# A change to a kernel

A Trainium2 kernel in raw Bass. Each change is traced through the code before it is run; then its result is given, and at the end why.

## The inputs

From the reference program:

~~~python
kernel_name = 'mk_gnn_resnorm_d4_gnn_r8_476dd4'
~~~

The reference program's inputs, by name, type and shape:

~~~text
x: float32 [12500, 32]
src: int32 [400000]
dst: int32 [400000]
edge_attr_2: float32 [400000, 2]
edge_attr_32: float32 [400000, 32]
edge_type_4: int32 [400000]
L0_gnn_W1: float32 [32, 64]
L0_gnn_b1: float32 [64]
L0_gnn_W2: float32 [64, 32]
L0_gnn_b2: float32 [32]
L0_gnn_Wg: float32 [32, 32]
L0_gnn_bg: float32 [32]
L1_gnn_weight: float32 [9, 32, 32]
L1_gnn_root_w: float32 [32, 32]
L1_gnn_root_b: float32 [32]
L2_gnn_w1_W: float32 [32, 32]
L2_gnn_w1_b: float32 [32]
L2_gnn_w2_W: float32 [32, 32]
L2_gnn_w2_b: float32 [32]
L2_gnn_a: float32 [1, 32]
L3_gnn_W1: float32 [96, 64]
L3_gnn_b1: float32 [64]
L3_gnn_W2: float32 [64, 32]
L3_gnn_b2: float32 [32]
~~~

## The kernel

This version passes the check below. Parts that the changes do not touch are left out, as marked.

~~~python
from contextlib import ExitStack
import concourse.bass as bass
from concourse import mybir
F32 = mybir.dt.float32
I32 = mybir.dt.int32
BF16 = mybir.dt.bfloat16
ALU = mybir.AluOpType
ACT = mybir.ActivationFunctionType
AX = mybir.AxisListType
N, E, D, H = 12500, 400000, 32, 64
P = 128
EPP = E // P
NP, NJ = 125, 100
T = 25
SLOTS = 5
LOOPS = EPP // (T * SLOTS)
T1 = 5
LOOPS1 = EPP // (T1 * SLOTS)
K1 = 9
HOT_PREP, HOT_GCN = 5, 2
GJ = 4
EARLY = 12
AT_EARLY = (SLOTS - 1) * T
LANES = 4
ENC = 5
CHUNKS = 5
CJ = NJ // CHUNKS
LEAD, ROOT_AT = 2, 3
GROUPS = CJ // GJ
BIG = 1e38
MAGIC = 12582912.0
EPS = 1e-5
def repeat(eng, count, start=0):
    def build(body):
        if start == 0:
            body(0)
        with eng.Fori(max(start, 1), count) as i:
            body(i)
    return build
def wait(eng, sem, value):
    if not isinstance(value, int) or value > 0:
        eng.wait_ge(sem, value)
def nth_use(i, b, ring):
    k = b % ring
    return k, i * len(range(k, SLOTS, ring)) + b // ring
class Chain:
    def __init__(self, eng, sem):
        self.eng, self.sem, self.n, self.base = eng, sem, 0, None
    def __call__(self, ins):
        ins.then_inc(self.sem, 1)
        self.n += 1
        self.eng.wait_ge(self.sem, self.n if self.base is None else self.base + self.n)
    def loop(self, i, per_iteration):
        if self.base is None:
            self.start = self.n
        self.n, self.per = 0, per_iteration
        self.base = i * per_iteration + self.start
    def end_loop(self, iterations):
        assert self.n == self.per, (self.n, self.per)
        self.n, self.base = self.start + iterations * self.per, None
class Pools:
    live = []
    def __init__(self, nc, stack, tag):
        self.nc, self.stack, self.tag = nc, stack, tag
    def sb(self, name, shape, dt=F32):
        return self.stack.enter_context(self.nc.sbuf_tensor(f"{self.tag}_{name}", shape, dt))
    def ps(self, name, shape):
        return self.stack.enter_context(self.nc.psum_tensor(f"{self.tag}_{name}", shape, F32))
    def sem(self, name):
        self.live.append(self.nc.alloc_semaphore(name=f"{self.tag}_{name}"))
        return self.live[-1]
    def sems(self, name, n=SLOTS):
        return [self.sem(f"{name}{k}") for k in range(n)]
def clear_semaphores(nc):
    nc.clear_and_free_semaphores(Pools.live)
    nc.all_engine_barrier()
    Pools.live.clear()
def by_partition(ap, parts=P):
    return ap.rearrange("(p t) f -> p t f", p=parts)
def spread(ap, shape):
    return ap.to_broadcast(shape)
def stage_indices(act, src, idx, idx_ready, gathered, tiles, loops):
    @repeat(act, loops)
    def _(i):
        for b in range(SLOTS):
            wait(act, gathered[b], i * (16 * tiles))
            act.activation(idx[:, b, :], src[:, bass.ds(i * (SLOTS * tiles) + b * tiles, tiles)],
                           ACT.Copy).then_inc(idx_ready[b], 1)
def stage_ahead(act, g, idx, idx_ready, tiles, i, b):
    act.activation(idx[:, b, :], g.src[:, bass.ds(i * (SLOTS * tiles) + b * tiles, tiles)],
                   ACT.Copy).then_inc(idx_ready[b], 1)
def gather_rows(pool, table, rows, idx, idx_ready, slot_free, gathered, tiles, loops, early=0):
    @repeat(pool, loops)
    def _(i):
        for b in range(SLOTS):
            wait(pool, idx_ready[b], i + 1)
            pool.nop(nofuse=True)
            wait(pool, slot_free[b], i)
            pool.nop(nofuse=True)
            for t in range(early if b == SLOTS - 1 else 0, tiles):
                pool.indirect_dma_start(
                    rows[:, b, t, :], None, table, bass.IndirectOffsetOnAxis(ap=idx[:, b, t:t + 1], axis=0)
                ).then_inc(gathered[b], 16)
def store_running(sp, running, run_rows, scanned, stored, loops):
    @repeat(sp, loops)
    def _(i):
        for b in range(SLOTS):
            wait(sp, scanned[b], i + 1)
            sp.dma_start(run_rows[:, bass.ds(i * (SLOTS * T) + b * T, T), :], running[:, b]).then_inc(stored[b], 16)
def finish_stores(sp, stored, loops):
    for b in range(SLOTS):
        sp.wait_ge(stored[b], 16 * loops)
def layer_norm(dve, chain, g, cols, tmp, var_ok, std_ok, n, done):
    wide = [NP, CJ, D]
    x, mean, var = g.x[:, cols, :], g.stat[:, 0, cols], g.stat[:, 1, cols]
    chain(dve.tensor_reduce(mean, x, AX.X, ALU.add))
    chain(dve.tensor_scalar(mean, mean, 1.0 / D, None, ALU.mult))
    chain(dve.tensor_tensor(x, x, spread(g.stat[:, 0, cols, None], wide), ALU.subtract))
    chain(dve.tensor_tensor(tmp[:, cols, 0:D], x, x, ALU.mult))
    chain(dve.tensor_reduce(var, tmp[:, cols, 0:D], AX.X, ALU.add))
    dve.tensor_scalar(var, var, 1.0 / D, EPS, ALU.mult, ALU.add).then_inc(var_ok, 1)
    dve.wait_ge(std_ok, n + 1)
    chain(dve.reciprocal(var, var))
    dve.tensor_tensor(x, x, spread(g.stat[:, 1, cols, None], wide), ALU.mult).then_inc(done, 1)
class Linear:
    def __init__(self, terms, width):
        self.terms, self.width, self.wide = terms, width, width * GJ > 512
def node_phase(nc, g, tag, run_rows, rows, before, linear, take, after, finish=None, table=None, sends=(),
               root_first=None, place=None):
    with ExitStack() as stack:
        m = Pools(nc, stack, tag)
        fetched, row_sent = m.sems("fetched", CHUNKS), m.sems("row_sent", 2)
        (link, made, var_ok, std_ok, normed, finished, staged, turned_ps, turned_sb, product, taken, taken_act,
         sent, root_in, root, placed, half, half_taken) = (m.sem(n) for n in (
             "link made var_ok std_ok normed finished staged turned_ps turned_sb product taken taken_act "
             "sent root_in root placed half half_taken").split())
        kinds = [k for k in (linear, table and table[0]) if k]
        nt = max([len(k.terms) for k in kinds], default=1)
        if kinds:
            stage, turned = m.sb("stage", [NP, 2, nt, GJ * D]), m.sb("turned", [P, 2, nt, NP])
            turn_ps, small_ps = m.ps("turn_ps", [P, 2, 512]), m.ps("small_ps", [NP, 2, 512])
        if table:
            row_stage = m.sb("row_stage", [NP, 2, GJ, table[1].shape[1]])
        if table and table[0].wide:
            wide_ps = m.ps("wide_ps", [NP, GJ, 512])
        lead = LEAD if table and table[0].wide else 0
        turns = []
        for c in range(CHUNKS):
            turns += [(c - 1, table[0], range(lead))] if lead and c else []
            turns += [(c, linear, range(GROUPS))] if linear else []
            turns += [(c - 1, table[0], range(lead, GROUPS))] if table and c else []
        turns += [(CHUNKS - 1, table[0], range(GROUPS))] if table else []
        jobs = [(c, k, u) for c, k, groups in turns for u in groups]
        def batch(c, kind):
            return [n for n, (c_, k, _) in enumerate(jobs) if c_ == c and k is kind]
        def cols_of(n):
            c, _, u = jobs[n]
            return slice(c * CJ + u * GJ, c * CJ + (u + 1) * GJ)
        def before_of(n, wide):
            return sum(1 for _, k, _ in jobs[:n] if k.wide == wide)
        def result(n):
            k = jobs[n][1]
            if k.wide:
                return wide_ps[:, :, 0:k.width]
            return small_ps[:, before_of(n, False) % 2, 0:GJ * k.width].rearrange("p (q w) -> p q w", q=GJ)
        def table_number(n):
            return sum(1 for _, k, _ in jobs[:n] if table and k is table[0])
        with nc.Block() as block:
            @block.gpsimd
            def _(pool):
                for c in range(CHUNKS):
                    for j in range(c * CJ, (c + 1) * CJ):
                        pool.indirect_dma_start(rows[:, j, :], None, run_rows, bass.IndirectOffsetOnAxis(
                            ap=g.end_idx[:, j:j + 1], axis=0)).then_inc(fetched[c], 16)
                if place is not None:
                    for c in range(CHUNKS):
                        pool.wait_ge(normed, c + 1)
                        for j in range(c * CJ, (c + 1) * CJ):
                            pool.indirect_dma_start(
                                place, bass.IndirectOffsetOnAxis(ap=g.start_idx[:, j:j + 1], axis=0),
                                g.x[:, j, :], None).then_inc(placed, 16)
                    pool.wait_ge(placed, 16 * NJ)
            @block.scalar
            def _(act):
                if root_first:
                    act.wait_ge(root_in, 1)
                    act.activation(root_first, root_first, ACT.Sqrt).then_inc(root, 1)
                def put(n):
                    act.wait_ge(turned_ps, n - 1) if n > 1 else None
                    for k, (tile, _) in enumerate(jobs[n][1].terms):
                        last = act.activation(stage[:, n % 2, k, :].rearrange("p (j f) -> p j f", f=D),
                                              tile[:, cols_of(n), :], ACT.Copy)
                    last.then_inc(staged, 1)
                def take_wide(n):
                    b, at = table_number(n), cols_of(n).start
                    if b >= 2:
                        act.wait_ge(row_sent[b % 2], 16 * (b // 2))
                    for q, ready, count, free in ((0, half, b, half_taken), (2, product, n, taken_act)):
                        act.wait_ge(ready, count + 1)
                        act.activation(row_stage[:, b % 2, q:q + 2, :], wide_ps[:, q:q + 2, 0:K1 * D], ACT.Copy)
                        act.activation(g.rooted[:, at + q:at + q + 2, :], wide_ps[:, q:q + 2, K1 * D:K1 * D + D],
                                       ACT.Copy).then_inc(free, 1)
                def root_of(c):
                    act.wait_ge(var_ok, c + 1)
                    cols = slice(c * CJ, (c + 1) * CJ)
                    act.activation(g.stat[:, 1, cols], g.stat[:, 1, cols], ACT.Sqrt).then_inc(std_ok, 1)
                def turn_rows(c, kind, first=0, last=GROUPS, root_after=None):
                    ns = batch(c, kind)[first:last]
                    put(ns[0])
                    for n in ns:
                        if root_after is not None and n == batch(c, kind)[ROOT_AT]:
                            root_of(root_after)
                        if n + 1 in ns:
                            put(n + 1)
                        act.wait_ge(turned_ps, n + 1)
                        act.wait_ge(product, n - 1) if n > 1 else None
                        k = len(kind.terms)
                        act.activation(turned[:, n % 2, 0:k, :],
                                       turn_ps[:, n % 2, 0:k * NP].rearrange("p (k n) -> p k n", n=NP),
                                       ACT.Copy).then_inc(turned_sb, 1)
                        if kind.wide and n > ns[0]:
                            take_wide(n - 1)
                    if kind.wide:
                        take_wide(ns[-1])
                for c in range(CHUNKS):
                    if lead and c:
                        act.wait_ge(normed, c)
                        turn_rows(c - 1, table[0], last=lead)
                    if linear:
                        act.wait_ge(made, c + 1)
                        turn_rows(c, linear)
                    if lead and c:
                        turn_rows(c - 1, table[0], first=lead, root_after=c)
                        continue
                    root_of(c)
                    if table and c:
                        act.wait_ge(normed, c)
                        turn_rows(c - 1, table[0])
                if table:
                    act.wait_ge(normed, CHUNKS)
                    turn_rows(CHUNKS - 1, table[0])
            @block.tensor
            def _(pe):
                def turn(n):
                    pe.wait_ge(staged, n + 1)
                    pe.wait_ge(turned_sb, n - 1) if n > 1 else None
                    for k in range(len(jobs[n][1].terms)):
                        last = pe.transpose(turn_ps[:, n % 2, k * NP:(k + 1) * NP], stage[:, n % 2, k, :],
                                            g.ident[0:NP, 0:NP])
                    last.then_inc(turned_ps, 1)
                for c, kind, groups in turns:
                    ns = [batch(c, kind)[u] for u in groups]
                    turn(ns[0])
                    for n in ns:
                        if n + 1 in ns:
                            turn(n + 1)
                        pe.wait_ge(turned_sb, n + 1)
                        b = before_of(n, kind.wide)
                        last_term = len(kind.terms) - 1
                        if kind.wide:
                            for q in range(GJ):
                                if b and q == 0:
                                    pe.wait_ge(half_taken, b)
                                if b and q == 2:
                                    pe.wait_ge(taken_act, b)
                                lanes = slice(D * q, D * q + D)
                                for k, (_, w) in enumerate(kind.terms):
                                    last = pe.matmul(wide_ps[:, q, 0:kind.width], turned[lanes, n % 2, k, :],
                                                     w[lanes, q, :], start=(k == 0), stop=(k == last_term))
                                if q == 1:
                                    last.then_inc(half, 1)
                        else:
                            if b >= 2:
                                pe.wait_ge(taken, b - 1)
                            for k, (_, w) in enumerate(kind.terms):
                                last = pe.matmul(result(n), turned[:, n % 2, k, :], w[:, :, :],
                                                 start=(k == 0), stop=(k == last_term))
                        last.then_inc(product, 1)
            @block.vector
            def _(dve):
                chain = Chain(dve, link)
                if root_first:
                    dve.tensor_scalar(root_first, g.deg[:, :], 1.0, None, ALU.add).then_inc(root_in, 1)
                    dve.wait_ge(root, 1)
                    chain(dve.reciprocal(root_first, root_first))
                def tables(c):
                    if table[0].wide:
                        return
                    for n in batch(c, table[0]):
                        b = table_number(n)
                        dve.wait_ge(product, n + 1)
                        if b >= 2:
                            dve.wait_ge(row_sent[b % 2], 16 * (b // 2))
                        dve.tensor_tensor(row_stage[:, b % 2], result(n),
                                          spread(table[2], [NP, GJ, table[0].width]), ALU.add).then_inc(taken, 1)
                for c in range(CHUNKS):
                    cols = slice(c * CJ, (c + 1) * CJ)
                    dve.wait_ge(fetched[c], 16 * CJ)
                    before(dve, chain, cols, made)
                    if linear:
                        for n in batch(c, linear):
                            dve.wait_ge(product, n + 1)
                            take(dve, result(n), cols_of(n)).then_inc(taken, 1)
                        dve.wait_ge(taken, before_of(batch(c, linear)[-1], False) + 1)
                    after(dve, chain, cols)
                    layer_norm(dve, chain, g, cols, rows, var_ok, std_ok, c, normed)
                    if finish:
                        dve.wait_ge(normed, c + 1)
                        finish(dve, chain, cols).then_inc(finished, 1)
                    if table and c:
                        tables(c - 1)
                if table:
                    tables(CHUNKS - 1)
            @block.sync
            def _(sp):
                def tables(c):
                    for n in batch(c, table[0]):
                        b = table_number(n)
                        if table[0].wide:
                            sp.wait_ge(half_taken, b + 1)
                            sp.wait_ge(taken_act, b + 1)
                        else:
                            sp.wait_ge(taken, n + 1)
                        sp.dma_start(by_partition(table[1], NP)[:, cols_of(n), :],
                                     row_stage[:, b % 2]).then_inc(row_sent[b % 2], 16)
                for c in range(CHUNKS):
                    cols = slice(c * CJ, (c + 1) * CJ)
                    sp.wait_ge(finished if finish else normed, c + 1)
                    for dram, tile in sends:
                        sp.dma_start(by_partition(dram, NP)[:, cols, :], tile[:, cols, :]).then_inc(sent, 16)
                    if table:
                        tables(c - 1) if c else None
                if table:
                    tables(CHUNKS - 1)
                if sends:
                    sp.wait_ge(sent, 16 * CHUNKS * len(sends))
                if table:
                    total = CHUNKS * GROUPS
                    sp.wait_ge(row_sent[0], 16 * ((total + 1) // 2))
                    sp.wait_ge(row_sent[1], 16 * (total // 2))
def carry(nc, g, kind, run_dram, tail):
    w = {"sum": D, "max": D, "softmax": D + 2}[kind]
    r = {"sum": D, "max": D, "softmax": D + 1}[kind]
    with ExitStack() as stack:
        m = Pools(nc, stack, f"carry{g.phase}")
        g.phase += 1
        ps = m.ps("ps", [P, 4, 512])
        tail_t, state = m.sb("tail_t", [r, P]), m.sb("state", [r, P + 1])
        head = m.sb("head", [P, w])
        tail_max, max_t = m.sb("tail_max", [P, r]), m.sb("max_t", [r, P])
        max_state, drift = m.sb("max_state", [r, P + 1]), m.sb("drift", [r, 2, P])
        new_max, fade = m.sb("new_max", [P, 1]), m.sb("fade", [P, 2])
        turned, scanned, back, exp_in, exp_out = (
            m.sem(x) for x in ("turned", "scanned", "back", "exp_in", "exp_out"))
        prepared, head_in, head_ok, head_out, link = (
            m.sem(x) for x in ("prepared", "head_in", "head_ok", "head_out", "link"))
        soft = kind == "softmax"
        with nc.Block() as block:
            @block.tensor
            def _(pe):
                if soft:
                    pe.wait_ge(prepared, 1)
                    pe.transpose(ps[0:r, 1, 0:P], tail_max[:, :], g.ident[:, :])
                pe.transpose(ps[0:r, 0, 0:P], tail[:, 0:r], g.ident[:, :]).then_inc(turned, 1)
                pe.wait_ge(scanned, 1)
                if soft:
                    pe.transpose(ps[:, 3, 0:r], max_state[:, 0:P], g.ident[0:r, 0:r])
                pe.transpose(ps[:, 2, 0:r], state[:, 0:P], g.ident[0:r, 0:r]).then_inc(back, 1)
            @block.scalar
            def _(act):
                if soft:
                    act.wait_ge(exp_in, 1)
                    act.activation(drift[:, :, :], drift[:, :, :], ACT.Exp).then_inc(exp_out, 1)
                    act.wait_ge(exp_in, 2)
                    act.activation(fade[:, :], fade[:, :], ACT.Exp).then_inc(exp_out, 1)
            @block.vector
            def _(dve):
                chain = Chain(dve, link)
                chain(dve.memset(state[:, 0:1], -BIG if kind == "max" else 0.0))
                if soft:
                    chain(dve.memset(max_state[:, 0:1], -BIG))
                    dve.tensor_copy(tail_max[:, :], spread(tail[:, D + 1:D + 2], [P, r])).then_inc(prepared, 1)
                dve.wait_ge(turned, 1)
                chain(dve.tensor_copy(tail_t[:, :], ps[0:r, 0, 0:P]))
                if kind == "sum":
                    dve.tensor_tensor_scan(state[:, 1:P + 1], g.keep_row[0:r, :], tail_t[:, :], 0.0,
                                           ALU.mult, ALU.add).then_inc(scanned, 1)
                elif kind == "max":
                    dve.tensor_tensor_scan(state[:, 1:P + 1], g.pen_row[0:r, :], tail_t[:, :], -BIG,
                                           ALU.add, ALU.max).then_inc(scanned, 1)
                else:
                    chain(dve.tensor_copy(max_t[:, :], ps[0:r, 1, 0:P]))
                    chain(dve.tensor_tensor_scan(max_state[:, 1:P + 1], g.pen_row[0:r, :], max_t[:, :], -BIG,
                                                 ALU.add, ALU.max))
                    chain(dve.tensor_tensor(drift[:, 0, :], max_state[:, 0:P], g.pen_row[0:r, :], ALU.add))
                    chain(dve.tensor_tensor(drift[:, 0, :], drift[:, 0, :], max_state[:, 1:P + 1], ALU.subtract))
                    dve.tensor_tensor(drift[:, 1, :], max_t[:, :], max_state[:, 1:P + 1],
                                      ALU.subtract).then_inc(exp_in, 1)
                    dve.wait_ge(exp_out, 1)
                    chain(dve.tensor_tensor(tail_t[:, :], tail_t[:, :], drift[:, 1, :], ALU.mult))
                    dve.tensor_tensor_scan(state[:, 1:P + 1], drift[:, 0, :], tail_t[:, :], 0.0,
                                           ALU.mult, ALU.add).then_inc(scanned, 1)
                dve.wait_ge(back, 1)
                dve.wait_ge(head_in, 16)
                if kind == "sum":
                    dve.tensor_tensor(head[:, :], head[:, :], ps[:, 2, 0:r], ALU.add).then_inc(head_ok, 1)
                elif kind == "max":
                    dve.tensor_tensor(head[:, :], head[:, :], ps[:, 2, 0:r], ALU.max).then_inc(head_ok, 1)
                else:
                    chain(dve.tensor_tensor(new_max[:, :], head[:, D + 1:D + 2], ps[:, 3, 0:1], ALU.max))
                    chain(dve.tensor_tensor(fade[:, 0:1], head[:, D + 1:D + 2], new_max[:, :], ALU.subtract))
                    dve.tensor_tensor(fade[:, 1:2], ps[:, 3, 0:1], new_max[:, :], ALU.subtract).then_inc(exp_in, 1)
                    dve.wait_ge(exp_out, 2)
                    chain(dve.tensor_scalar(head[:, 0:r], head[:, 0:r], fade[:, 0:1], None, ALU.mult))
                    chain(dve.tensor_copy(head[:, D + 1:D + 2], new_max[:, :]))
                    dve.scalar_tensor_tensor(head[:, 0:r], ps[:, 2, 0:r], fade[:, 1:2], head[:, 0:r],
                                             ALU.mult, ALU.add).then_inc(head_ok, 1)
            @block.gpsimd
            def _(pool):
                rows = run_dram[0:E + P, 0:w]
                pool.indirect_dma_start(head[:, :], None, rows, bass.IndirectOffsetOnAxis(
                    ap=g.head_idx[:, 0:1], axis=0)).then_inc(head_in, 16)
                pool.wait_ge(head_ok, 1)
                pool.indirect_dma_start(rows, bass.IndirectOffsetOnAxis(ap=g.head_idx[:, 0:1], axis=0),
                                        head[:, :], None).then_inc(head_out, 16)
                pool.wait_ge(head_out, 16)
def digits(dve, chain, ids, high, low, scratch):
    chain(dve.tensor_scalar(scratch[:, :], ids, 0.5, 1.0 / NJ, ALU.add, ALU.mult))
    chain(dve.tensor_scalar(scratch[:, :], scratch[:, :], -0.5, MAGIC, ALU.add, ALU.add))
    chain(dve.tensor_scalar(high[:, :], scratch[:, :], -MAGIC, None, ALU.add))
    chain(dve.scalar_tensor_tensor(low[:, :], high[:, :], -float(NJ), ids, ALU.mult, ALU.add))
def mark(dve, hot, b, steps, high, low, at):
    dve.tensor_tensor(hot[:, b, 0:NP, :], steps[:, :, :],
                      spread(high[:, None, bass.ds(at, T)], [P, NP, T]), ALU.is_equal)
    return dve.tensor_tensor(hot[:, b, NP:NP + NJ, :], steps[:, 0:NJ, :],
                             spread(low[:, None, bass.ds(at, T)], [P, NJ, T]), ALU.is_equal)
def count(pe, counts, hot, b):
    for t in range(T):
        last = pe.matmul(counts, hot[:, b, 0:NP, t], hot[:, b, NP:NP + NJ, t], start=False, stop=False,
                         skip_group_check=True)
    return last
def prepare(nc, g, a, spare):
    with ExitStack() as stack:
        m = Pools(nc, stack, "prep")
        dst_i, next_i = g.dst_i, g.next_i
        hot = m.sb("hot", [P, HOT_PREP, NP + NJ, T], BF16)
        nothing = m.sb("nothing", [P, NP], BF16)
        step_i, step_f = m.sb("step_i", [P, NP], I32), m.sb("step_f", [P, NP])
        w1, w2b, b1 = m.sb("w1", [P, GJ, H]), m.sb("w2b", [H + 1, D]), m.sb("b1", [H, 1])
        avec, w2l2 = m.sb("avec", [D, 1]), m.sb("w2l2", [D, D])
        acol = m.sb("acol", [D, P])
        stage, turned, hid = m.sb("stage", [NP, 2, GJ * D]), m.sb("turned", [P, 2, NP]), m.sb("hid", [H + 1, 2, GJ * NP])
        early_idx, early = m.sb("early_idx", [P, 2, EARLY // 2], I32), m.sb("early", [P, 2, EARLY // 2, D])
        counts, small_ps = m.ps("counts", [NP, 512]), m.ps("small_ps", [P, 512])
        turn_ps, hid_ps, h0_ps = (m.ps(n, [P, 2, 512]) for n in ("turn_ps", "hid_ps", "h0_ps"))
        names = ("src_in dst_in border x_in enc_in w_in filled link consts hid_one nothing_ok staged turned_ps "
                 "turned_sb hid_ready hid_sb h0_ready h0_out counted trash_ok rows_ok rows_ps ab_ok ab_ps root root_in "
                 "zero_out edges score_sb weights_zero table_ok table_out encoded").split()
        s = {n: m.sem(n) for n in names}
        marked, used = m.sems("marked", HOT_PREP), m.sems("used", HOT_PREP)
        early_ready, early_in, early_out = (m.sems(n, 2) for n in ("early_ready", "early_in", "early_out"))
        across = [(q, slice(D * q, D * q + D)) for q in range(GJ)]
        encoder = [(w1[r, q, :], a["L0_gnn_W1"]) for q, r in across]
        encoder += [(w2b[0:H, :], a["L0_gnn_W2"]), (w2b[H:H + 1, :], a["L0_gnn_b2"][None, :]),
                    (b1[:, :], a["L0_gnn_b1"][:, None])]
        others = [(avec[:, :], a["L2_gnn_a"].rearrange("z i -> i z")), (w2l2[:, :], a["L2_gnn_w2_W"])]
        for q, r in across:
            others += [(g.wg[r, q, :], a["L0_gnn_Wg"]),
                       (g.w_p[r, q, :], a["L3_gnn_W1"][0:D, :]),
                       (g.w_d[r, q, :], a["L3_gnn_W1"][D:2 * D, :]),
                       (g.w_e[r, q, :], a["L3_gnn_W1"][2 * D:3 * D, :]),
                       (g.w_y[r, q, 0:K1 * D].rearrange("i (k o) -> i k o", k=K1),
                        a["L1_gnn_weight"].rearrange("k i o -> i k o")),
                       (g.w_y[r, q, K1 * D:K1 * D + D], a["L1_gnn_root_w"].rearrange("o i -> i o")),
                       (g.w_s[r, q, :], a["L2_gnn_w1_W"].rearrange("o i -> i o")),
                       (g.w_a[r, q, :], a["L2_gnn_w2_W"].rearrange("o i -> i o"))]
        others += [(g.w_v[H * q:H * q + H, q, :], a["L3_gnn_W2"]) for q in range(2)]
        others += [(g.bias[:, k, 0:v.shape[0]], v[None, :].to_broadcast([P, v.shape[0]])) for k, v in enumerate(
            a[n] for n in ("L0_gnn_bg", "L1_gnn_root_b", "L2_gnn_w1_b", "L2_gnn_w2_b", "L3_gnn_b2", "L3_gnn_b1"))]
        with nc.Block() as block:
            @block.sync
            def _(sp):
                sp.dma_start(g.src[:, 0:EPP], a["src"].rearrange("(p t) -> p t", p=P)).then_inc(s["src_in"], 16)
                sp.dma_start(dst_i[:, 1:EPP + 1], a["dst"].rearrange("(p t) -> p t", p=P)).then_inc(s["dst_in"], 16)
                sp.wait_ge(s["filled"], 1)
                col = a["dst"].rearrange("(p t) -> p t", p=P)
                sp.dma_start(dst_i[1:P, 0:1], col[0:P - 1, EPP - 1:EPP],
                             allow_slow_non_contiguous=True).then_inc(s["border"], 16)
                sp.dma_start(next_i[0:P - 1, :], col[1:P, 0:1],
                             allow_slow_non_contiguous=True).then_inc(s["border"], 16)
                sp.dma_start(g.x[:, :, :], by_partition(a["x"], NP)).then_inc(s["x_in"], 16)
                sp.wait_ge(s["weights_zero"], 1)
                for tile, dram in encoder:
                    sp.dma_start(tile, dram, allow_slow_non_contiguous=True).then_inc(s["enc_in"], 16)
                for tile, dram in others:
                    sp.dma_start(tile, dram, allow_slow_non_contiguous=True).then_inc(s["w_in"], 16)
                sp.wait_ge(s["h0_out"], NJ // GJ)
                sp.dma_start(by_partition(g.encoded, NP), g.h0[:, :, :]).then_inc(s["encoded"], 16)
                sp.wait_ge(s["nothing_ok"], 1)
                for run in spare:
                    sp.dma_start(run[E:E + P, :], g.zeros[:, 0:run.shape[1]]).then_inc(s["zero_out"], 16)
                sp.wait_ge(s["zero_out"], 16 * len(spare))
                sp.wait_ge(s["dst_in"], 16)
                sp.wait_ge(s["border"], 32)
                @repeat(sp, LOOPS)
                def _(i):
                    for k in range(2):
                        wait(sp, early_in[k], (i + 1) * (8 * EARLY))
                        sp.dma_start(g.early_rows[:, bass.ds(i * EARLY + k * (EARLY // 2), EARLY // 2), :],
                                     early[:, k]).then_inc(early_out[k], 16)
                for k in range(2):
                    sp.wait_ge(early_out[k], 16 * LOOPS)
                sp.wait_ge(s["table_ok"], 1)
                sp.dma_start(by_partition(g.table, NP), g.m0[:, :, :]).then_inc(s["table_out"], 16)
                sp.wait_ge(s["table_out"], 16)
            @block.scalar
            def _(act):
                act.wait_ge(s["enc_in"], 16 * len(encoder))
                act.wait_ge(s["x_in"], 16)
                act.wait_ge(s["hid_one"], 1)
                @repeat(act, NJ // GJ // ENC)
                def _(i):
                    for step in range(ENC + 3):
                        n = i * ENC + step
                        if step < ENC:
                            k = step % 2
                            act.activation(stage[:, k, :].rearrange("p (j f) -> p j f", f=D),
                                           g.x[:, bass.ds(n * GJ, GJ), :], ACT.Copy).then_inc(s["staged"], 1)
# ... lines 529 to 545 left out
                def _(i):
                    for k in range(2):
                        wait(act, early_in[k], i * (8 * EARLY))
                        act.activation(early_idx[:, k, :],
                                       g.src[:, bass.ds(i * (SLOTS * T) + (AT_EARLY + k * (EARLY // 2)), EARLY // 2)],
                                       ACT.Copy).then_inc(early_ready[k], 1)
# ... lines 552 to 566 left out
                def _(i):
                    for k in range(2):
                        wait(pool, early_ready[k], i + 1)
                        pool.nop(nofuse=True)
                        wait(pool, early_out[k], i * 16)
                        pool.nop(nofuse=True)
                        for t in range(EARLY // 2):
                            pool.indirect_dma_start(early[:, k, t, :], None, g.encoded, bass.IndirectOffsetOnAxis(
                                ap=early_idx[:, k, t:t + 1], axis=0)).then_inc(early_in[k], 16)
# ... lines 576 to 581 left out
                def count_slot(i, b):
                    k, n = nth_use(i, b, HOT_PREP)
                    wait(pe, marked[k], n + 1)
                    count(pe, counts[:, 0:NJ], hot, k).then_inc(used[k], 1)
# ... lines 586 to 612 left out
                def _(i):
                    for b in range(SLOTS):
                        count_slot(i, b)
# ... lines 616 to 638 left out
                def _(i):
                    for b in range(SLOTS):
                        k, n = nth_use(i, b, HOT_PREP)
                        wait(dve, used[k], n)
                        mark(dve, hot, k, g.steps, g.high, g.low, i * (SLOTS * T) + b * T).then_inc(marked[k], 1)
# ... lines 644 to 654 left out
def write_rows(nc, tag, pairs):
    with ExitStack() as stack:
        m = Pools(nc, stack, tag)
        sent = m.sem("sent")
        with nc.Block() as block:
            @block.sync
            def _(sp):
                for dram, rows in pairs:
                    sp.dma_start(by_partition(dram, NP), rows).then_inc(sent, 16)
                sp.wait_ge(sent, 16 * len(pairs))
def gcn_edges(nc, g):
    with ExitStack() as stack:
# ... lines 667 to 689 left out
        with nc.Block() as block:
            @block.scalar
            def _(act):
                @repeat(act, LOOPS)
                def _(i):
                    for b in range(SLOTS):
                        wait(act, gathered[b], i * (16 * (T - EARLY if b == SLOTS - 1 else T)))
                        stage_ahead(act, g, idx, idx_ready, T, i, b)
                    act.wait_ge(turned_ps, i + 1)
                    for k in range(EARLY // LANES):
                        last = act.activation(hot_high_t[:, k * LANES:(k + 1) * LANES, :],
                                              turn_ps[:, k, :].rearrange("p (t e) -> p t e", e=P), ACT.Copy)
                    last.then_inc(turned_sb, 1)
            @block.gpsimd
            def _(pool):
                pool.memset(below[:, :], 1.0).then_inc(below_ok, 1)
                pool.wait_ge(below_ok, 1)
                pool.affine_select(out=below[:, :], in_=below[:, :], compare_op=ALU.is_gt, fill=0.0,
                                   base=0, pattern=[[1, NP]], channel_multiplier=-1).then_inc(below_ok, 1)
                gather_rows(pool, g.table[:, 0:D], rows, idx, idx_ready, scanned, gathered, T, LOOPS, EARLY)
# ... lines 710 to 715 left out
                def _(i):
                    sp.dma_start(rows[:, SLOTS - 1, 0:EARLY, :],
                                 g.early_rows[:, bass.ds(i * EARLY, EARLY), :]).then_inc(early_in, 16)
                    for b in range(SLOTS):
                        sp.dma_start(fill[:, bass.ds(i * (SLOTS * T * D) + b * T * D, T * D)],
                                     zero_slot[:, :]).then_inc(zeroed, 16)
                        wait(sp, scanned[b], i + 1)
                        sp.dma_start(run_rows[:, bass.ds(i * (SLOTS * T) + b * T, T), :],
                                     running[:, b]).then_inc(stored[b], 16)
# ... lines 725 to 761 left out
            def _(dve):
# ... lines 763 to 780 left out
                def _(i):
                    for b in range(SLOTS):
# ... lines 783 to 794 left out
                        if b == SLOTS - 1:
# ... lines 796 to 808 left out
                            dve.wait_ge(scaled, i + 1)
                        wait(dve, gathered[b], (i + 1) * (16 * (T - EARLY if b == SLOTS - 1 else T)))
                        wait(dve, stored[b], i * 16)
                        before = (b - 1) % SLOTS
                        wait(dve, scanned[before], i + 1 if b else i)
                        for f in range(D):
                            last = dve.tensor_tensor_scan(
# ... lines 816 to 865 left out
        def before(dve, chain, cols, made):
            chain(dve.tensor_tensor(agg[:, cols, :], agg[:, cols, :], spread(g.mask[:, cols, None], wide), ALU.mult))
            chain(dve.tensor_tensor(agg[:, cols, :], agg[:, cols, :], g.m0[:, cols, :], ALU.add))
            dve.tensor_tensor(agg[:, cols, :], agg[:, cols, :], spread(norm_dst[:, cols, None], wide),
                              ALU.mult).then_inc(made, 1)
        def take(dve, ps, cols):
            return dve.tensor_tensor(out[:, cols, :], ps, spread(g.bias[0:NP, 0:1, 0:D], [NP, GJ, D]), ALU.add)
        def after(dve, chain, cols):
            chain(dve.scalar_tensor_tensor(out[:, cols, :], out[:, cols, :], 0.0, g.h0[:, cols, :], ALU.max, ALU.add))
            chain(dve.tensor_tensor(g.x[:, cols, :], g.x[:, cols, :], out[:, cols, :], ALU.add))
# ... lines 876 to 896 left out
                def _(i):
                    wait(act, based, i + 1)
                    for b in range(SLOTS):
                        wait(act, gathered[b], (i + 1) * (16 * T1))
                        stage_ahead(act, g, idx, idx_ready, T1, i + 1, b)
                        wait(act, slot_free[b], i)
                        for t in range(T1):
                            for c in range(2):
                                last = act.activation(
                                    halves[:, b, t, c, :], rows[:, b, t, c * 3 * D:(c + 1) * 3 * D], ACT.Copy,
                                    scale=coef[:, b * T1 + t, 0, c:c + 1])
                        last.then_inc(halved, 1)
            @block.gpsimd
            def _(pool):
                gather_rows(pool, g.spline_rows, rows, idx, idx_ready, slot_free, gathered, T1, LOOPS1)
            @block.sync
            def _(sp):
                sp.dma_start(place[:, 0:EPP, :],
                             a["edge_attr_2"].rearrange("(p t) c -> p t c", p=P)).then_inc(placed, 16)
                run_rows = by_partition(g.run[0:E, 0:D])
                @repeat(sp, LOOPS1)
                def _(i):
                    wait(sp, scanned, i + 1)
                    sp.dma_start(run_rows[:, bass.ds(i * T, T), :], running[:, 0]).then_inc(stored, 16)
                sp.wait_ge(stored, 16 * LOOPS1)
# ... lines 922 to 924 left out
                def basis(i):
                    chain(dve.tensor_scalar(coef[:, :, :, 1], place[:, bass.ds(i * T, T), :], 0.0, 1.0,
                                            ALU.max, ALU.min))
                    dve.tensor_scalar(coef[:, :, :, 0], coef[:, :, :, 1], -2.0, 1.0, ALU.mult, ALU.add)
                    chain(dve.tensor_scalar(coef[:, :, :, 2], coef[:, :, :, 1], 2.0, -1.0, ALU.mult, ALU.add))
                    chain(dve.tensor_tensor(coef[:, :, :, 1], coef[:, :, :, 0], coef[:, :, :, 2], ALU.max))
                    dve.tensor_scalar(coef[:, :, :, 1], coef[:, :, :, 1], -1.0, 1.0, ALU.mult, ALU.add)
                    dve.tensor_scalar(coef[:, :, :, 0], coef[:, :, :, 0], 0.0, None, ALU.max)
                    dve.tensor_scalar(coef[:, :, :, 2], coef[:, :, :, 2], 0.0, None, ALU.max).then_inc(based, 1)
# ... lines 934 to 966 left out
def spline_nodes(nc, g):
    with ExitStack() as stack:
# ... lines 969 to 973 left out
        def before(dve, chain, cols, made):
            chain(dve.tensor_scalar(mean[:, cols], g.deg[:, cols], 1.0, None, ALU.max))
            chain(dve.reciprocal(mean[:, cols], mean[:, cols]))
            chain(dve.tensor_tensor(mean[:, cols], mean[:, cols], g.mask[:, cols], ALU.mult))
            chain(dve.tensor_tensor(agg[:, cols, :], agg[:, cols, :], spread(mean[:, cols, None], wide), ALU.mult))
        def after(dve, chain, cols):
            chain(dve.tensor_tensor(agg[:, cols, :], agg[:, cols, :], g.rooted[:, cols, :], ALU.add))
            chain(dve.tensor_tensor(agg[:, cols, :], agg[:, cols, :], spread(g.bias[0:NP, 1:2, 0:D], wide), ALU.add))
            chain(dve.tensor_tensor(g.x[:, cols, :], g.x[:, cols, :], agg[:, cols, :], ALU.add))
        def finish(dve, chain, cols):
            chain(dve.tensor_copy(table[:, cols, 0:D], g.x[:, cols, :]))
            chain(dve.tensor_tensor(agg[:, cols, :], g.x[:, cols, :], spread(g.score_w[0:NP, None, :], wide), ALU.mult))
            return dve.tensor_reduce(table[:, cols, D:D + 1], agg[:, cols, :], AX.X, ALU.add)
        node_phase(nc, g, "spl_node", g.run[0:E + P, 0:D], agg, before, None, None, after, finish,
                   sends=[(g.att_rows, table)])
def attention_edges(nc, g):
    with ExitStack() as stack:
# ... lines 991 to 997 left out
        with nc.Block() as block:
            @block.scalar
            def _(act):
                for b in range(SLOTS):
                    stage_ahead(act, g, idx, idx_ready, T, 0, b)
                @repeat(act, LOOPS)
                def _(i):
                    for b in range(SLOTS):
                        wait(act, gathered[b], (i + 1) * (16 * T))
                        stage_ahead(act, g, idx, idx_ready, T, i + 1, b)
                        wait(act, exp_in, i * SLOTS + b + 1)
                        act.activation(drift[:, :, :], drift[:, :, :], ACT.Exp).then_inc(exp_out, 1)
            @block.gpsimd
            def _(pool):
                gather_rows(pool, g.att_rows, rows, idx, idx_ready, scanned, gathered, T, LOOPS)
            @block.sync
            def _(sp):
                store_running(sp, running, by_partition(g.run[0:E, 0:D + 2]), scanned, stored, LOOPS)
                finish_stores(sp, stored, LOOPS)
            @block.vector
            def _(dve):
# ... lines 1019 to 1023 left out
                def _(i):
                    chain.loop(i, 8 * SLOTS)
                    for b in range(SLOTS):
# ... lines 1027 to 1041 left out
                        wait(dve, stored[b], i * 16)
                        wait(dve, scanned[before], i + 1 if b else i)
                        chain(dve.tensor_copy(running[:, b, :, D + 1], top[:, 1:T + 1]))
                        for f in range(D + 1):
# ... lines 1046 to 1052 left out
def attention_nodes(nc, g):
    with ExitStack() as stack:
# ... lines 1055 to 1059 left out
        def before(dve, chain, cols, made):
            chain(dve.tensor_tensor(share[:, cols], state[:, cols, D], g.mask[:, cols], ALU.mult))
            chain(dve.scalar_tensor_tensor(share[:, cols], share[:, cols], 1.0, g.mask[:, cols], ALU.add, ALU.subtract))
            chain(dve.reciprocal(share[:, cols], share[:, cols]))
            chain(dve.tensor_tensor(share[:, cols], share[:, cols], g.mask[:, cols], ALU.mult))
            dve.tensor_tensor(agg[:, cols, :], state[:, cols, 0:D], spread(share[:, cols, None], wide),
                              ALU.mult).then_inc(made, 1)
        def take(dve, ps, cols):
            return dve.tensor_tensor(out[:, cols, :], ps, spread(g.bias[0:NP, 2:3, 0:D], [NP, GJ, D]), ALU.add)
        def after(dve, chain, cols):
            chain(dve.tensor_tensor(agg[:, cols, :], spread(g.mask[:, cols, None], wide),
                                    spread(g.bias[0:NP, 3:4, 0:D], wide), ALU.mult))
            chain(dve.tensor_tensor(out[:, cols, :], out[:, cols, :], agg[:, cols, :], ALU.add))
            chain(dve.tensor_tensor(g.x[:, cols, :], g.x[:, cols, :], out[:, cols, :], ALU.add))
        node_phase(nc, g, "att_node", g.run[0:E + P, 0:D + 2], state, before, Linear([(agg, g.w_a), (g.x, g.w_s)], D),
                   take, after, table=(Linear([(g.x, g.w_p)], H), g.mlp_rows, g.bias[0:NP, 5:6, 0:H]),
                   sends=[(g.table, g.x)], place=g.fill_rows)
def mlp_edges(nc, g, a):
    GE = 5
    PER = T // GE
    GROUPS = SLOTS * PER
    with ExitStack() as stack:
# ... lines 1082 to 1094 left out
        with nc.Block() as block:
# ... lines 1096 to 1100 left out
                def load(i, b, at):
                    sp.dma_start(first_rows[:, b], places[:, bass.ds(at, T), :]).then_inc(loaded[b], 16)
                    sp.dma_start(attr[:, b], attrs[:, bass.ds(at, T), :]).then_inc(loaded[b], 16)
# ... lines 1104 to 1106 left out
                def _(i):
                    for b in range(SLOTS):
                        wait(sp, scanned[b], i + 1)
                        sp.dma_start(run_rows[:, bass.ds(i * (SLOTS * T) + b * T, T), :],
                                     running[:, b]).then_inc(stored[b], 16)
                        load(i, b, (i + 1) * (SLOTS * T) + b * T)
# ... lines 1113 to 1118 left out
            def _(pool):
                pool.indirect_dma_start(x_dst[:, SLOTS - 1, T - 1, :], None, g.table[:, 0:D],
                                        bass.IndirectOffsetOnAxis(ap=g.first_dst[:, 0:1], axis=0)).then_inc(first, 16)
                gather_rows(pool, g.mlp_rows, rows, idx, idx_ready, scanned, gathered, T, LOOPS)
# ... lines 1123 to 1163 left out
            def _(pe):
                @repeat(pe, LOOPS)
                def _(i):
                    n = i * GROUPS
                    def turn(s):
                        b, at, k = s // PER, s % PER * GE, s % 2
                        if s % PER == 0:
                            wait(pe, loaded[b], (i + 1) * 32)
                            wait(pe, spread_ok[b], i + 1)
                        wait(pe, turned_sb, n + max(s - 1, 0))
                        for c, (tile, lo, hi) in enumerate(((attr, 0, 4), (x_dst, 0, 4), (attr, 4, 5), (x_dst, 4, 5))):
                            last = pe.transpose(in_ps[0:(hi - lo) * D, k, c * P:c * P + P],
                                                tile[:, b, at + lo:at + hi, :].rearrange("p t f -> p (t f)"), g.ident[:, :])
                        last.then_inc(turned, 1)
                    def first_product(s):
                        k = s % 2
                        wait(pe, turned_sb, n + s + 1)
                        wait(pe, summed, n + max(s - 1, 0))
                        for lanes, t, c in ((slice(0, P), 0, 0), (slice(0, D), 4, 2)):
                            out = hid_ps[:, k, t * H:(t + 4) * H] if t == 0 else hid_ps[:, k, t * H:t * H + H]
                            wide = slice(0, 4 if t == 0 else 1)
                            pe.matmul(out, in_t[lanes, k, c, :], g.w_e[lanes, wide, :], start=True, stop=False)
                            last = pe.matmul(out, in_t[lanes, k, c + 1, :], g.w_d[lanes, wide, :],
                                             start=False, stop=True)
                        last.then_inc(product, 1)
                    def turn_hidden(s):
                        k = s % 2
                        wait(pe, summed, n + s + 1)
                        wait(pe, hid_turned_sb, n + max(s - 1, 0))
                        for c in range(3):
                            w = 2 * H if c < 2 else H
                            last = pe.transpose(hid_t_ps[0:w, k, c * P:c * P + P], hid[:, k, c * 2 * H:c * 2 * H + w],
                                                g.ident[:, :])
                        last.then_inc(hid_turned, 1)
                    def second_product(s):
                        k = s % 2
                        wait(pe, hid_turned_sb, n + s + 1)
                        wait(pe, value_sb, n + max(s - 1, 0))
                        for c in range(3):
                            lanes, wide = (slice(0, P), slice(0, 2)) if c < 2 else (slice(0, H), slice(0, 1))
                            at = 2 * c * D
                            last = pe.matmul(val_ps[:, k, at:at + (2 * D if c < 2 else D)], hid_t[lanes, k, c, :],
                                             g.w_v[lanes, wide, :], start=True, stop=True)
                        last.then_inc(valued, 1)
# ... lines 1208 to 1212 left out
            def _(dve):
# ... lines 1214 to 1217 left out
                def _(i):
                    n = i * GROUPS
                    def spread_rows(b):
                        at, before = i * (SLOTS * T) + b * T, (b - 1) % SLOTS
                        wait(dve, loaded[b], (i + 1) * 32)
                        wait(dve, spread_ok[before], i + 1 if b else i)
                        for f in range(D):
                            last = dve.tensor_tensor_scan(
                                x_dst[:, b, :, f], g.keep[:, bass.ds(at, T)], first_rows[:, b, :, f],
                                x_dst[:, before, T - 1, f:f + 1], ALU.mult, ALU.add)
                        last.then_inc(spread_ok[b], 1)
                    def add_source(s):
                        b, at, k = s // PER, s % PER * GE, s % 2
                        if s % PER == 0:
                            wait(dve, gathered[b], (i + 1) * (16 * T))
                        wait(dve, product, n + s + 1)
                        wait(dve, hid_turned, n + max(s - 1, 0))
                        dve.tensor_tensor(hid[:, k, :], hid_ps[:, k, 0:GE * H],
                                          rows[:, b, at:at + GE, :].rearrange("p t f -> p (t f)"),
                                          ALU.add).then_inc(summed, 1)
                    def maximum(b):
                        at, before = i * (SLOTS * T) + b * T, (b - 1) % SLOTS
                        wait(dve, value_sb, n + (b + 1) * PER)
                        wait(dve, stored[b], i * 16)
                        wait(dve, scanned[before], i + 1 if b else i)
                        for f in range(D):
                            last = dve.tensor_tensor_scan(
                                running[:, b, :, f], g.pen[:, bass.ds(at, T)], value[:, b % 2, :, f],
                                running[:, before, T - 1, f:f + 1], ALU.add, ALU.max)
                        last.then_inc(scanned[b], 1)
# ... lines 1248 to 1257 left out
def mlp_nodes(nc, g, out):
    with ExitStack() as stack:
# ... lines 1260 to 1263 left out
        def before(dve, chain, cols, made):
            chain(dve.tensor_tensor(top[:, cols, :], top[:, cols, :], spread(g.mask[:, cols, None], wide), ALU.mult))
            chain(dve.tensor_tensor(top[:, cols, :], top[:, cols, :], spread(g.pen_node[:, cols, None], wide), ALU.add))
            chain(dve.tensor_tensor(top[:, cols, :], top[:, cols, :], spread(g.bias[0:NP, 4:5, 0:D], wide), ALU.add))
        def after(dve, chain, cols):
            chain(dve.tensor_tensor(top[:, cols, :], top[:, cols, :], g.x[:, cols, :], ALU.max))
            chain(dve.tensor_tensor(g.x[:, cols, :], g.x[:, cols, :], top[:, cols, :], ALU.add))
        node_phase(nc, g, "mlp_node", g.run[0:E + P, 0:D], top, before, None, None, after, sends=[(out, g.x)])
class Globals:
    pass
def graph_layers(nc, a, out, stop=99):
# ... lines 1275 to 1277 left out
    with ExitStack() as stack:
# ... lines 1279 to 1298 left out
        dram = lambda name, shape: nc.dram_tensor(name, shape, F32, kind="Internal").ap()
# ... lines 1300 to 1328 left out
        if stop > 3:
            g.run = runs[D]
            mlp_edges(nc, g, a)
            mlp_nodes(nc, g, out)
        else:
            write_rows(nc, "result", [(out, g.x[:, :, :])])
_INS = ['x', 'src', 'dst', 'edge_attr_2', 'edge_attr_32', 'L0_gnn_W1', 'L0_gnn_b1', 'L0_gnn_W2', 'L0_gnn_b2',
        'L0_gnn_Wg', 'L0_gnn_bg', 'L1_gnn_weight', 'L1_gnn_root_w', 'L1_gnn_root_b', 'L2_gnn_w1_W', 'L2_gnn_w1_b',
        'L2_gnn_w2_W', 'L2_gnn_w2_b', 'L2_gnn_a', 'L3_gnn_W1', 'L3_gnn_b1', 'L3_gnn_W2', 'L3_gnn_b2']
def kernel(**inputs):
# ... lines 1339 to 1343 left out
    for name in _INS:
        v = _np.ascontiguousarray(inputs[name])
        arrays[f"in_{name}"] = v
        aps[name] = nc.dram_tensor(f"in_{name}", v.shape, mybir.dt.from_np(v.dtype), kind="ExternalInput").ap()
    out = nc.dram_tensor("out_x", (N, D), F32, kind="ExternalOutput").ap()
# ... lines 1349 to 1352 left out
~~~

## The check

Each version is built for the chip and then run in the instruction-level simulator with its race detector on. The run must end, and the outputs must be finite and agree with the reference within bounds. A version can fail by a data race, a semaphore race, a deadlock, NaN or inf, wrong values, a read of memory that it has not written, or a refusal by the build. The simulator fills memory that was never written with NaN and refuses most reads of bytes that still belong to an earlier tile.

## Change 1, to the kernel above

~~~diff
--- before.py
+++ after.py
@@ -25,7 +25,7 @@
 ENC = 5
 CHUNKS = 5
 CJ = NJ // CHUNKS
-LEAD, ROOT_AT = 2, 3
+LEAD, ROOT_AT = 1, 4
 GROUPS = CJ // GJ
 BIG = 1e38
 MAGIC = 12582912.0
~~~

### Trace

1. The only hunk sets `LEAD, ROOT_AT` from 2, 3 to 1, 4. `LEAD` feeds `lead` in `node_phase`, which orders `turns` and `jobs` and so the PSUM, stage and `row_stage` slots. `ROOT_AT` sets where ScalarE calls `root_of(c)`, which waits on `var_ok` and increments `std_ok`. Shapes do not change.

2. Which phase is touched? `lead = LEAD if table and table[0].wide else 0`, where wide means width * GJ > 512. The att_node table has H = 64, and 256 is not wide. spl_node and mlp_node pass no table. Part of gcn_nodes is left out, but `g.rooted` is written in `take_wide`, with widths K1*D = 288 plus 32, and spline_nodes `after` reads it. The node phase preceding it must therefore carry the 320-wide table: 1280 > 512, wide. Its printed `take` and 32-wide bias indicate a linear of width 32, which is not wide.

3. Job list with CJ = 20, GROUPS = 5. Jobs 0-4 are linear chunk 0. For c = 1, job 5 is table chunk 0 group 0, jobs 6-10 are linear chunk 1, and jobs 11-14 are table chunk 0 groups 1-4. So `batch(0, table[0])` is [5, 11, 12, 13, 14], with table numbers 0, 1, 2, 3, 4.

4. Does index 4 exist inside the slice? `batch(c, kind)[ROOT_AT]` is job 14, and `ns` = [11, 12, 13, 14] contains it. No index error occurs and `root_of` is not skipped. It is called at the head of the last trip.

5. Do PE and ScalarE still agree in order? PE walks `turns`; ScalarE does lead with `last=lead`, then linear, then `first=lead`. Both give 5, then 6-10, then 11-14. The transpose prefetch stays inside each `ns` on both. For wide job 11, PE waits `half_taken` and `taken_act` >= 1, both supplied by the take of job 5. This part closes.

6. ScalarE by hand, c = 1. Lead: `take_wide(5)` has b = 0, so no row_sent wait. Linear 6-10: VectorE takes the small results, with `taken` waits at b-1, and these progress. Then trip n = 11 has no take. Trip n = 12 runs `take_wide(11)`, b = 1, with no row_sent wait.

7. Trip n = 13: `root_after` does not match, since the match is 14. `put(14)` passes on `turned_ps` >= 13 once PE has turned job 12. `turned_ps` reaches 14 and `product` >= 12 is met by job 11. Then `take_wide(12)` has b = 2 and issues `act.wait_ge(row_sent[b % 2], 16 * (b // 2))`, that is row_sent[0] >= 16. Who supplies that 16?

8. The only increment of row_sent is the sync queue's `sp.dma_start(...).then_inc(row_sent[b % 2], 16)` inside `tables(c)`. The sync loop calls nothing at c = 0. At c = 1 it first executes `sp.wait_ge(finished if finish else normed, c + 1)`, so 2, and only afterwards `tables(0)`. If `finish` exists, it too follows `dve.wait_ge(normed, c + 1)`. Either way normed must reach 2.

9. Who raises normed to 2? The last line of `layer_norm` for chunk 1, after `dve.wait_ge(std_ok, n + 1)` with n = 1, so std_ok >= 2. `root_of(0)` gave 1 when c was 0. The second comes only from `root_of(1)`, which now sits at the head of trip n = 14, behind `take_wide(12)` on the same ScalarE stream.

10. The cycle: ScalarE at b = 2 needs row_sent[0]; sync needs normed 2; VectorE needs std_ok 2; ScalarE must pass trip 13 to give it. The Trainium skill states that each engine has its own instruction stream, synchronised through semaphores, and that ScalarE is strict FIFO, so the later `root_of` cannot overtake the wait.

11. Check against the old constants: lead takes were b = 0 and 1, `ns` held groups 2, 3, 4, and `root_of(1)` stood at the head of the group 3 trip, before `take_wide` of group 2 (b = 2). Exactly two takes, matching the two `row_stage` slots, preceded the root. Now a third take precedes it, so the count analysis agrees with the passing code.

12. Middle and last chunks (c = 2 to 4) would show the same shape, but c = 1 is never left. The final `turn_rows(CHUNKS - 1, ...)` has no `root_after` and is unreachable. att_node has lead = 0 and `root_of` outside `turn_rows`, hence unchanged.

13. Weighing: PSUM slots and job order close. The four-wait cycle at job 12 holds on every schedule, and no unordered access from the hunk precedes it. The forecast is a hang in the wide-table GCN node phase.

Verdict before the run: it deadlocks (chance of passing: 2 in 100).

### Result

The version deadlocked.

~~~text
DeadlockException: Deadlock detected!
simulate(): machine quiescent with 33 timeline(s) still parked — deadlock:
  core 0 I-3430: parked on SemWait { wait: SyncWait { sync_type: semaphore, id: 207, ant_name: Some("gcn_node_row_sent0"), wait_mode: sem_ge_imm, wait_value: Some(16), wait_reg: None }, receive_overhead_ns: 4 }
  core 0 I-3877: parked on SemWait { wait: SyncWait { sync_type: semaphore, id: 226, ant_name: Some("gcn_node_half_taken"), wait_mode: sem_ge_imm, wait_value: Some(3), wait_reg: None }, receive_overhead_ns: 29 }
  core 0 I-4254: parked on SemWait { wait: SyncWait { sync_type: semaphore, id: 212, ant_name: Some("gcn_node_std_ok"), wait_mode: sem_ge_imm, wait_value: Some(2), wait_reg: None }, receive_overhead_ns: 7 }
[cut]
~~~

## Trying a fix

Step 10 names this cycle: `gcn_node_row_sent0` at 16 is ScalarE, `gcn_node_std_ok` at 2 is VectorE; `half_taken` at 3 is TensorE behind them. Sync's line is cut. The `ROOT_AT` change needs chunk 0's stores before `normed` 2; reordering sync supplies them and keeps both constants.

~~~diff
--- before.py
+++ after.py
@@ -326,9 +326,9 @@
                 for c in range(CHUNKS):
                     cols = slice(c * CJ, (c + 1) * CJ)
+                    if table and c:
+                        tables(c - 1)
                     sp.wait_ge(finished if finish else normed, c + 1)
                     for dram, tile in sends:
                         sp.dma_start(by_partition(dram, NP)[:, cols, :], tile[:, cols, :]).then_inc(sent, 16)
-                    if table:
-                        tables(c - 1) if c else None
                 if table:
                     tables(CHUNKS - 1)
~~~

Job 5's store now needs only `half_taken` and `taken_act` at 1, so `row_sent[0]` reaches 16, job 12 is taken and `root_of(1)` follows. Later chunks repeat this. Each store still waits for its takes, and slot reuse still waits for `row_sent`. In att_node, sends move behind the previous chunk's table stores, but no engine waits for those sends before the end. The remaining risk is left-out code relying on the old order; no space is added. Chance of passing: 93 in 100.

The patched version passed the check.

The run confirms that the cycle is gone; the patched version was not run on a chip. The patch cures the fault with both constants kept. "needs chunk 0's stores before `normed` 2" is too wide: only job 5's store must have completed by then. "needs only" omits `normed` (or `finished`) at 1, which sync passes at c = 0. The patch gives up early att_node sends: from c = 1 they queue behind the previous chunk's table stores.

## Why change 1 failed

The deciding rule comes from the code's own waits: a take that reuses a `row_stage` slot needs that slot's store first, so the store must not depend on a signal that ScalarE gives after the take. Before the change, `ROOT_AT` 3 put `root_of(c)` ahead of the first take that needed a store held behind `normed` c + 1. ScalarE is strict FIFO by the Trainium skill, so a chip would hang too; not run.

The trace in hindsight. The forecast was right. Steps 7 to 10 decided it. Step 13 is false in "four-wait cycle": step 10 holds three waits, on `row_sent[0]`, on `normed` (or `finished`) and on `std_ok`, closed by ScalarE's program order. Step 2 inferred the wide table from partly left-out lines; the `gcn_node` names in the message agree with that. Step 8 left open whether `finish` exists, which does not matter to the cycle. The trace named no second fault, and the patched version showed none.

To carry over. When a constant moves a signal later in one engine's stream, count how many ring slots are filled before it, and follow each slot's release through the other engines to see whether it needs that same signal.
